# A change to a kernel

A Trainium2 kernel in raw Bass. Each change is traced through the code before it is run; then its result is given, and at the end why.

## The kernel

This version passes the check below. Parts that the changes do not touch are left out, as marked.

~~~python
import concourse.bass as bass
from concourse import mybir
from contextlib import ExitStack
def fsmn_ternary_layer(nc, x_in, W1_in, b1_in, W2_in, b2_in, mw_in, w_in, alpha_in, bias_in,
                       ident_in, tapsum_in, out):
    f32 = mybir.dt.float32
    f32r = mybir.dt.float32r
    ALU = mybir.AluOpType
    ACT = mybir.ActivationFunctionType
    AX = mybir.AxisListType
    B, S, D = x_in.shape
    TAPS = mw_in.shape[0] - 1
    P = 128
    KH = D // P
    TILES = B * S // P
    CH = 4
    N = CH * P
    CHUNKS = TILES // CH
    CPB = CHUNKS // B
    L = 32
    Q = P // L
    NB = S // L
    LAGS = (TAPS + L - 2) // L + 1
    LEAD = LAGS - 1
    G = KH * L
    GS = 4
    SLOTS = 4
    USES = G // GS // SLOTS
    RUN = LAGS * L
    WROW = P
    assert L - 1 + RUN <= WROW
    C_TAPS, C_TAIL, C_SUM, C_MW0, C_B1, C_ALL = 0, TAPS, 2 * TAPS, 2 * TAPS + 1, 2 * TAPS + 2, 2 * TAPS + 3
    EPS = 1e-5
    WARM = 16
    FIRST = 3
    THRESH = 0.7 / (D * D)
    x_dram = x_in.rearrange("b (t p) c -> p (b t) c", p=P)
    out_dram = out.rearrange("b (t p) c -> p (b t) c", p=P)
    taps_dram = nc.dram_tensor("padded_taps", [Q, G, WROW], f32, kind="Internal")
    ctx = ExitStack()
    with ctx:
        def sb(name, shape, dt=f32):
            return ctx.enter_context(nc.sbuf_tensor(name, shape, dt))
        def sem(name):
            return ctx.enter_context(nc.semaphore(name))
        x = sb("x", [P, TILES, D])
        p = sb("p", [P, G, B, LEAD + NB])
        runs = sb("runs", [P, G, RUN])
        T = [sb(f"T{s}", [P, GS, LAGS, Q, L]) for s in range(SLOTS)]
        y = sb("y", [P, G, B * NB])
        yT0 = p[:, 0:L, :, :].rearrange("p g b n -> p (g b n)")[:, 0:B * S]
        yT1 = [sb(f"yT1_{j}", [P, N]) for j in range(2)]
        xn = [sb(f"xn{j}", [P, CH, D]) for j in range(2)]
        hi = [[sb(f"hi{j}{h}", [P, N], f32r) for h in range(KH)] for j in range(2)]
        lo = [[sb(f"lo{j}{h}", [P, N], f32r) for h in range(KH)] for j in range(2)]
        ffn = [sb(f"ffn{u}", [P, 2 * D]) for u in range(2)]
        stats = [sb(f"stats{j}", [P, CH, 6]) for j in range(2)]
        meanvar = [sb(f"meanvar{j}", [P, CH, 2]) for j in range(2)]
# ... lines 59 to 66 left out
        ones = sb("ones", [P, P])
        tapsum = sb("tapsum", [TAPS + 2, C_ALL])
        mw = sb("mw", [TAPS + 2, D])
        W1 = sb("W1", [P, KH, D])
        W2 = sb("W2", [P, KH, D])
        W1h, W1l = sb("W1h", [P, KH, D], f32r), sb("W1l", [P, KH, D], f32r)
        W2h, W2l = sb("W2h", [P, KH, D], f32r), sb("W2l", [P, KH, D], f32r)
        w, tern = (ffn[u][:, :].rearrange("p (h d) -> p h d", h=KH) for u in range(2))
        wneg = yT1[0][:, :].rearrange("p (h d) -> p h d", h=KH)
        wabs = sb("wabs", [P, 1])
        warm = sb("warm", [P, 1])
        wT = sb("wT", [P, KH, D], f32r)
        delta = sb("delta", [P, 2])
        alpha = sb("alpha", [P, 1])
        biases = sb("biases", [P, 2, D])
        taps = sb("taps", [P, KH, C_ALL])
        wpad = sb("wpad", [P, KH, WROW])
        xsums = sb("xsums", [P, KH, CHUNKS])
        xsum = sb("xsum", [P, KH, B])
# ... lines 86 to 88 left out
        constT = sb("constT", [P, KH, B, P])
        tail = sb("tail", [P, KH, TAPS])
        biasrow = sb("biasrow", [P, D])
        rows = sb("rows", [P, B, D])
        edge = sb("edge", [TAPS, D])
        def bank(name):
            return ctx.enter_context(nc.psum_tensor(name, [P, N], f32))
        xT_ps = [bank(f"xT_ps{h}") for h in range(KH)]
        pT_ps = [bank(f"pT_ps{h}") for h in range(KH)]
        o_ps = [bank(f"o_ps{u}") for u in range(2)]
        y_ps = [bank(f"y_ps{u}") for u in range(2)]
# ... lines 100 to 105 left out
        zeroed = sem("zeroed")
# ... lines 107 to 110 left out
        runs_loaded = sem("runs_loaded")
        T_built = [sem(f"T_built{s}") for s in range(SLOTS)]
        stats_done, agg_done, var_done, std_done = sem("stats_done"), sem("agg_done"), sem("var_done"), sem("std_done")
        rinv_done, newt_done, newt2_done, rstd_done = sem("rinv_done"), sem("newt_done"), sem("newt2_done"), sem("rstd_done")
# ... lines 115 to 119 left out
        pT_mm = [sem(f"pT_mm{h}") for h in range(KH)]
        p_done = [sem(f"p_done{h}") for h in range(KH)]
        o_mm = [sem(f"o_mm{u}") for u in range(2)]
        o_taken = [sem(f"o_taken{u}") for u in range(2)]
        ffn_added = [sem(f"ffn_added{u}") for u in range(2)]
        xsum_done, total_mm, const_a, const_done = sem("xsum_done"), sem("total_mm"), sem("const_a"), sem("const_done")
        constT_done, tail_done, rows_mm, edge_mm = sem("constT_done"), sem("tail_done"), sem("rows_mm"), sem("edge_mm")
        biasrow_done, rows_done, edge_done, rows_added, edge_added = (
            sem("biasrow_done"), sem("rows_done"), sem("edge_done"), sem("rows_added"), sem("edge_added"))
        y_mm = [sem(f"y_mm{u}") for u in range(2)]
        y_done = [sem(f"y_done{u}") for u in range(2)]
        first_half_used = sem("first_half_used")
        yT0_done, yT1_done = sem("yT0_done"), sem("yT1_done")
        yhi_done = [sem(f"yhi_done{h}") for h in range(KH)]
        ylo_done = [sem(f"ylo_done{h}") for h in range(KH)]
        out_done = [sem(f"out_done{u}") for u in range(2)]
        out_stored = sem("out_stored")
        ds = bass.ds
        chunk_tiles = lambda k, first=0, count=CH: ds(k * CH + first, count)
        turn = lambda k: k + 2
        block = ctx.enter_context(nc.Block())
        def build_T(engine, s, q, use):
            rows_q = slice(q * L, (q + 1) * L)
            engine.tensor_copy(T[s][rows_q, :, :, q, :],
                               runs[rows_q, ds(use * (SLOTS * GS) + s * GS, GS), :].rearrange("p g (l j) -> p g l j", j=L)
                               ).then_inc(T_built[s], 1)
        @block.sync
        def _(sp):
            def load_x(k):
                sp.dma_start(x[:, k * CH:(k + 1) * CH, :], x_dram[:, k * CH:(k + 1) * CH, :]).then_inc(x_loaded[k], 16)
            for u in range(2):
                sp.dma_start(x[:, 2 * u:2 * u + 2, :], x_dram[:, 2 * u:2 * u + 2, :]).then_inc(x0_loaded[u], 16)
            sp.dma_start(W1[:, :, :], W1_in.rearrange("(h p) c -> p h c", p=P)).then_inc(W1_loaded, 16)
            sp.dma_start(ident[:, :], ident_in).then_inc(ident_loaded, 16)
            load_x(1)
            sp.dma_start(w, w_in.rearrange("(h p) d -> p h d", p=P)).then_inc(w_loaded, 16)
            sp.dma_start(mw[0:TAPS + 1, :], mw_in).then_inc(mw_loaded, 16)
            sp.dma_start(mw[TAPS + 1:TAPS + 2, :], b1_in.rearrange("(a c) -> a c", a=1)).then_inc(mw_loaded, 16)
            sp.dma_start(tapsum[:, :], tapsum_in).then_inc(mw_loaded, 16)
            load_x(2)
            sp.dma_start(alpha[:, :], alpha_in.partition_broadcast(P)).then_inc(small_loaded, 16)
            sp.dma_start(biases[:, 0, :], b2_in.partition_broadcast(P)).then_inc(small_loaded, 16)
            sp.dma_start(biases[:, 1, :], bias_in.partition_broadcast(P)).then_inc(small_loaded, 16)
            for k in range(3, CHUNKS // 2):
                load_x(k)
            sp.wait_ge(wpad_done, 1)
            for q in range(Q):
                sp.dma_start(taps_dram[q, :, :].rearrange("(h r) x -> r h x", h=KH),
                             wpad[q * L:(q + 1) * L, :, :]).then_inc(taps_stored, 16)
            for k in range(CHUNKS // 2, CHUNKS):
                load_x(k)
            sp.wait_ge(taps_stored, 16 * Q)
            for q in range(Q):
                sp.dma_start(runs[q * L:(q + 1) * L, :, :],
                             bass.AP(tensor=taps_dram, offset=q * G * WROW, ap=[[1, L], [WROW, G], [1, RUN]])
                             ).then_inc(runs_loaded, 16)
            sp.dma_start(W2[:, :, :], W2_in.rearrange("(h p) c -> p h c", p=P)).then_inc(W2_loaded, 16)
            def store(k, u):
                sp.wait_ge(out_done[u], k + 1)
                sp.dma_start(out_dram[:, chunk_tiles(k, 2 * u, 2), :], x[:, chunk_tiles(k, 2 * u, 2), :]
                             ).then_inc(out_stored, 16)
            with sp.Fori(0, CHUNKS - 1) as k:
                for u in range(2):
                    store(k, u)
            store(CHUNKS - 1, 0)
            for t in range(2):
                sp.wait_ge(out_done[1], CHUNKS + t)
                sp.dma_start(out_dram[:, TILES - 2 + t, :], x[:, TILES - 2 + t, :]).then_inc(out_stored, 16)
            sp.wait_ge(out_stored, 16 * (2 * CHUNKS + 1))
        @block.gpsimd
        def _(pool):
            nc.gpsimd.memset(ones[:, :], 1.0).then_inc(zeroed, 1)
            nc.gpsimd.memset(wpad[:, :, :], 0.0).then_inc(zeroed, 1)
            nc.gpsimd.memset(p[:, :, :, 0:LEAD], 0.0).then_inc(zeroed, 1)
            for s in range(SLOTS):
                if s == SLOTS - 1:
                    pool.wait_ge(W1h_done, 1)
                    nc.gpsimd.tensor_tensor(W1l[:, :, :], W1[:, :, :], W1h[:, :, :].bitcast(f32),
                                            ALU.subtract).then_inc(W1l_done, 1)
                nc.gpsimd.memset(T[s][:, :, :, :, :], 0.0).then_inc(zeroed, 1)
            pool.wait_ge(delta_done, 2)
            nc.gpsimd.tensor_scalar(wneg, w, delta[:, 1:2], None, ALU.is_lt).then_inc(wneg_done, 1)
            pool.wait_ge(zeroed, 2)
            pool.wait_ge(taps_done, 1)
            nc.gpsimd.tensor_copy(wpad[:, :, L - 1:L - 1 + TAPS], taps[:, :, 0:TAPS]).then_inc(wpad_done, 1)
            pool.wait_ge(small_loaded, 16 * 3)
            nc.gpsimd.tensor_tensor(biasrow[:, :], biases[:, 0, :], biases[:, 1, :], ALU.add).then_inc(biasrow_done, 1)
            def add_ffn(k):
                for u in range(2):
                    pool.wait_ge(o_taken[u], k + 1)
                    at = x[:, chunk_tiles(k, 2 * u, 2), :]
                    nc.gpsimd.tensor_tensor(at, at, ffn[u][:, :].rearrange("p (t c) -> p t c", t=2),
                                            ALU.add).then_inc(ffn_added[u], 1)
            with pool.Fori(0, CHUNKS - 1) as k:
                add_ffn(k)
            pool.wait_ge(rows_done, 1)
            for b in range(B):
                with pool.Fori(0, 2 * CPB) as k:
                    at = x[:, ds(k * 2 + b * (2 * 2 * CPB), 2), :]
                    pool.wait_ge(ffn_added[1], CHUNKS - 1)
                    nc.gpsimd.tensor_tensor(at, at, rows[:, b:b + 1, :].to_broadcast([P, 2, D]),
                                            ALU.add).then_inc(rows_added, 1)
            pool.wait_ge(edge_done, 1)
            pool.wait_ge(rows_added, 2 * CHUNKS)
            for b in range(B):
                at = x[0:TAPS, b * CPB * CH, :]
                if b:
                    pool.wait_ge(edge_added, b)
                nc.gpsimd.tensor_tensor(at, at, edge[:, :], ALU.add).then_inc(edge_added, 1)
            add_ffn(CHUNKS - 1)
            def y_low(k, j):
                pool.wait_ge(yhi_done[0], k + 1)
                nc.gpsimd.tensor_tensor(lo[j][0][:, :], yT0[:, ds(k * N, N)], hi[j][0][:, :].bitcast(f32),
                                        ALU.subtract).then_inc(ylo_done[0], 1)
            with pool.Fori(0, CHUNKS // 2) as i:
                for j in range(2):
                    y_low(2 * i + j, j)
        @block.scalar
        def _(act):
            def root(n, j, tiles=slice(0, CH)):
                act.wait_ge(var_done, n)
                nc.scalar.activation(std[j][:, tiles], var[j][:, tiles], ACT.Sqrt).then_inc(std_done, 1)
            def normalise_tile(k, j, t):
                return nc.scalar.activation(xn[j][:, t, :], x[:, k * CH + t, :], ACT.Identity,
                                            bias=shift[j][:, t:t + 1], scale=rstd[j][:, t:t + 1])
            def normalise(k, j, reused):
                act.wait_ge(shift_done, turn(k))
                if reused:
                    act.wait_ge(xT_mm[KH - 1], k - 1)
                for t in range(CH):
                    last = normalise_tile(k, j, t)
                last.then_inc(xn_done, 1)
            def x_high(k, j, reused):
                for h in range(KH):
                    act.wait_ge(xT_mm[h], k + 1)
                    if reused and h == 0:
                        act.wait_ge(o_mm[1], k - 1)
                    nc.scalar.activation(hi[j][h][:, :], xT_ps[h][:, :], ACT.Copy,
                                         accum_out=xsums[:, h, ds(k, 1)]).then_inc(hi_done[h], 1)
            def take_ffn(k):
                for u in range(2):
                    act.wait_ge(o_mm[u], k + 1)
                    act.wait_ge(ffn_added[u], k)
                    nc.scalar.activation(ffn[u][:, :], o_ps[u][:, :], ACT.Copy,
                                         scale=alpha[:, 0:1]).then_inc(o_taken[u], 1)
            act.wait_ge(zeroed, 1)
            nc.scalar.activation(warm[:, :], ones[:, 0:1], ACT.Sqrt)
            root(1, 0, slice(0, 2))
            act.wait_ge(W1_loaded, 16)
            nc.scalar.activation(W1h[:, :, :], W1[:, :, :], ACT.Copy).then_inc(W1h_done, 1)
            root(2, 0, slice(2, CH))
            def normalise_first(k, j):
                act.wait_ge(shift_done, turn(k) if k else 1)
                if k >= 2:
                    act.wait_ge(xT_mm[KH - 1], k - 1)
                for t in range(2):
                    normalise_tile(k, j, t).then_inc(xn_first[0], 1)
            normalise_first(0, 0)
            act.wait_ge(w_loaded, 16)
            nc.scalar.activation(wneg, w, ACT.Abs, accum_out=wabs[:, 0:1]).then_inc(wabs_done, 1)
            x_high(0, 0, False)
            root(turn(1), 1)
            normalise_first(1, 1)
            x_high(1, 1, False)
            act.wait_ge(wT_mm, 1)
            nc.scalar.activation(wT[:, :, :], y_ps[1][:, :].rearrange("p (h o) -> p h o", h=KH),
                                 ACT.Copy).then_inc(wT_done, 1)
            root(turn(2), 0)
            normalise_first(2, 0)
            act.wait_ge(small_loaded, 16 * 3)
            take_ffn(0)
            def first_phase(k, j, more=2):
                if more >= 2:
                    root(turn(k + 2), j)
                if more >= 1:
                    x_high(k + 1, 1 - j, True)
                if more >= 2:
                    normalise(k + 2, j, True)
                take_ffn(k)
            first_phase(1, 1)
            with act.Fori(1, CHUNKS // 2 - 1) as i:
                for j in range(2):
                    first_phase(2 * i + j, j)
            first_phase(CHUNKS - 2, 0, more=1)
            act.wait_ge(W2_loaded, 16)
            nc.scalar.activation(W2h[:, :, :], W2[:, :, :], ACT.Copy).then_inc(W2h_done, 1)
            def take_y(i, s):
                act.wait_ge(y_mm[s % 2], i * (SLOTS // 2) + s // 2 + 1)
                nc.scalar.activation(y[:, ds(i * (SLOTS * GS) + s * GS, GS), :],
                                     y_ps[s % 2][:, :].rearrange("p (g n) -> p g n", g=GS),
                                     ACT.Copy).then_inc(y_done[s % 2], 1)
            def y_high_first(k, j):
                act.wait_ge(yT0_done, k + 1)
                nc.scalar.activation(hi[j][0][:, :], yT0[:, ds(k * N, N)], ACT.Copy).then_inc(yhi_done[0], 1)
            def y_high_second(k, j):
                act.wait_ge(yT1_done, k + 1)
                nc.scalar.activation(hi[j][1][:, :], yT1[j][:, :], ACT.Copy).then_inc(yhi_done[1], 1)
            with act.Fori(0, USES - 1) as i:
                for s in range(SLOTS):
                    take_y(i, s)
            take_ffn(CHUNKS - 1)
            for s in range(SLOTS):
                if s == 2:
                    for j in range(2):
                        act.wait_ge(o_mm[1], j + CHUNKS - 1)
                        y_high_first(j, j)
                take_y(USES - 1, s)
            for j in range(2):
                y_high_second(j, j)
            with act.Fori(1, CHUNKS // 2) as i:
                for j in range(2):
                    k = 2 * i + j
                    act.wait_ge(first_half_used, k - 1)
                    y_high_first(k, j)
                    act.wait_ge(o_mm[1], k + CHUNKS - 1)
                    y_high_second(k, j)
        @block.vector
        def _(dve):
            V = nc.vector
            def tile_statistics(k, j, tiles):
                for t in tiles:
                    V.bn_stats(stats[j][:, t, :], x[:, k * CH + t, :]).then_inc(stats_done, 1)
            def aggregate(k, j, tiles):
                dve.wait_ge(stats_done, k * CH + tiles[-1] + 1)
                for t in tiles:
                    last = V.bn_aggr(meanvar[j][:, t, :], stats[j][:, t, :])
                last.then_inc(agg_done, 1)
            def variance(n, j, tiles=slice(0, CH)):
                dve.wait_ge(agg_done, n)
                V.tensor_scalar(var[j][:, tiles], meanvar[j][:, tiles, 1], EPS, None, ALU.add).then_inc(var_done, 1)
            def statistics(k, j):
                dve.wait_ge(x_loaded[k], 16)
                tile_statistics(k, j, range(CH))
                aggregate(k, j, range(CH))
                variance(turn(k), j)
            def invert(n, j, tiles=slice(0, CH)):
                dve.wait_ge(std_done, n)
                V.reciprocal(rinv[j][:, tiles], std[j][:, tiles]).then_inc(rinv_done, 1)
            def newton_a(n, j, tiles=slice(0, CH)):
                dve.wait_ge(rinv_done, n)
                V.scalar_tensor_tensor(newt[j][:, tiles], rinv[j][:, tiles], -0.5, rinv[j][:, tiles],
                                       ALU.mult, ALU.mult).then_inc(newt_done, 1)
            def newton_b(n, j, tiles=slice(0, CH)):
                dve.wait_ge(newt_done, n)
                V.tensor_tensor(newt2[j][:, tiles], newt[j][:, tiles], var[j][:, tiles], ALU.mult).then_inc(newt2_done, 1)
            def newton_c(n, j, tiles=slice(0, CH)):
                dve.wait_ge(newt2_done, n)
                V.scalar_tensor_tensor(rstd[j][:, tiles], newt2[j][:, tiles], 1.5, rinv[j][:, tiles],
                                       ALU.add, ALU.mult).then_inc(rstd_done, 1)
            def shifts(n, j, tiles=slice(0, CH)):
                dve.wait_ge(rstd_done, n)
                V.scalar_tensor_tensor(shift[j][:, tiles], meanvar[j][:, tiles, 0], -1.0, rstd[j][:, tiles],
                                       ALU.mult, ALU.mult).then_inc(shift_done, 1)
            def x_low(k, j, h):
                dve.wait_ge(hi_done[h], k + 1)
                V.tensor_tensor(lo[j][h][:, :], xT_ps[h][:, :], hi[j][h][:, :].bitcast(f32),
                                ALU.subtract).then_inc(lo_done[h], 1)
            def to_filter_layout(k, h):
                dve.wait_ge(pT_mm[h], k + 1)
                dst = p[:, h * L:(h + 1) * L, ds(k // CPB, 1), ds((k % CPB) * (N // L) + LEAD, N // L)]
                V.transpose(dst.rearrange("p r b n -> p (b n) r"),
                            pT_ps[h][:, :].rearrange("p (n i) -> p n i", i=L)[:, :, ::-1]).then_inc(p_done[h], 1)
            def normalise_rest(k, j):
                dve.wait_ge(shift_done, turn(k))
                if k >= 2:
                    dve.wait_ge(xT_mm[KH - 1], k - 1)
                for t in range(2, CH):
                    V.tensor_scalar(xn[j][:, t, :], x[:, k * CH + t, :], rstd[j][:, t:t + 1], shift[j][:, t:t + 1],
                                    ALU.mult, ALU.add).then_inc(xn_first[1], 1)
            a, b = slice(0, 2), slice(2, CH)
            dve.wait_ge(x0_loaded[0], 16)
# ... lines 391 to 408 left out
            def invert_fully(k, j):
                invert(turn(k), j)
                newton_a(turn(k), j)
                newton_b(turn(k), j)
                newton_c(turn(k), j)
                shifts(turn(k), j)
            statistics(1, 1)
            dve.wait_ge(wsum_mm, 1)
            V.tensor_scalar(delta[:, 0:1], y_ps[1][:, 0:1], THRESH, None, ALU.mult).then_inc(delta_done, 1)
            V.tensor_scalar(delta[:, 1:2], y_ps[1][:, 0:1], -THRESH, None, ALU.mult).then_inc(delta_done, 1)
            x_low(0, 0, 0)
            x_low(0, 0, 1)
            invert_fully(1, 1)
            normalise_rest(1, 1)
            dve.wait_ge(taps_mm, 1)
            V.tensor_copy(taps[:, :, :], y_ps[0][:, 0:KH * C_ALL].rearrange("p (h c) -> p h c", h=KH)).then_inc(taps_done, 1)
            dve.wait_ge(wneg_done, 1)
            V.scalar_tensor_tensor(tern, w, delta[:, 0:1], wneg, ALU.is_gt, ALU.subtract).then_inc(tern_done, 1)
            to_filter_layout(0, 0)
            dve.wait_ge(x_loaded[2], 16)
# ... lines 429 to 437 left out
            def first_phase(k, j, more=2):
                if more >= 2:
                    statistics(k + 2, j)
                to_filter_layout(k, 0)
                if more >= 2:
                    invert(turn(k + 2), j)
                to_filter_layout(k, 1)
                if more >= 2:
                    newton_a(turn(k + 2), j)
                    newton_b(turn(k + 2), j)
                    newton_c(turn(k + 2), j)
                    shifts(turn(k + 2), j)
                if more >= 1:
                    x_low(k + 1, 1 - j, 0)
                    x_low(k + 1, 1 - j, 1)
            for k in range(1, CHUNKS - 2):
                first_phase(k, k % 2)
            dve.wait_ge(runs_loaded, 16 * Q)
            dve.wait_ge(zeroed, 3 + SLOTS)
            def build_slot(s, i):
                for q in range(Q):
                    build_T(V, s, q, i)
            build_slot(0, 0)
            first_phase(CHUNKS - 2, 0, more=1)
            build_slot(1, 0)
            V.tensor_reduce(xsum[:, :, :], xsums[:, :, :].rearrange("p h (b k) -> p h b k", b=B),
                            axis=AX.X, op=ALU.add).then_inc(xsum_done, 1)
            first_phase(CHUNKS - 1, 1, more=0)
            V.tensor_tensor(b1sum[:, :], taps[:, :, C_B1], taps[:, :, C_SUM], ALU.mult).then_inc(const_a, 1)
            for h in range(KH):
                last = V.tensor_scalar(tail[:, h, :], taps[:, h, C_TAIL:C_TAIL + TAPS], taps[:, h, C_B1:C_B1 + 1], None, ALU.mult)
            last.then_inc(tail_done, 1)
            dve.wait_ge(total_mm, 1)
            for h in range(KH):
                V.scalar_tensor_tensor(total[:, h, :], taps[:, h, C_B1:C_B1 + 1].to_broadcast([P, B]), float(S),
                                       xT_ps[0][:, B * h:B * h + B], ALU.mult, ALU.add).then_inc(const_a, 1)
            dve.wait_ge(const_a, 1 + KH)
            for h in range(KH):
                V.tensor_scalar(const[:, h, :], total[:, h, :], taps[:, h, C_MW0:C_MW0 + 1], b1sum[:, h:h + 1],
                                ALU.mult, ALU.add).then_inc(const_done, 1)
            dve.wait_ge(const_done, KH)
            V.tensor_copy(constT[:, :, :, :], const[:, :, :].unsqueeze(3).to_broadcast([P, KH, B, P])).then_inc(constT_done, 1)
            dve.wait_ge(rows_mm, 1)
            dve.wait_ge(biasrow_done, 1)
            for b in range(B):
                last = V.tensor_tensor(rows[:, b, :], xT_ps[1][:, b * D:(b + 1) * D], biasrow[:, :], ALU.add)
            last.then_inc(rows_done, 1)
            dve.wait_ge(edge_mm, 1)
            V.tensor_copy(edge[:, :], pT_ps[0][0:TAPS, 0:D]).then_inc(edge_done, 1)
            def from_filter_layout(dst, k, h):
                src = y[:, h * L:(h + 1) * L, ds(k * (N // L), N // L)].rearrange("p r n -> p n r")
                return V.transpose(dst.rearrange("p (n i) -> p n i", i=L), src)
            for s in range(2, SLOTS):
                build_slot(s, 0)
            def rebuild_slot(i, s):
                dve.wait_ge(y_mm[s % 2], (i - 1) * (SLOTS // 2) + s // 2 + 1)
                build_slot(s, i)
            assert USES // KH + 1 == USES - 1
            with dve.Fori(1, USES - 1) as i:
                for s in range(SLOTS):
                    rebuild_slot(i, s)
            dve.wait_ge(W2h_done, 1)
            V.tensor_tensor(W2l[:, :, :], W2[:, :, :], W2h[:, :, :].bitcast(f32), ALU.subtract).then_inc(W2l_done, 1)
            for u in range(2):
                dve.wait_ge(y_done[u], G // GS // KH // 2)
            for s in range(SLOTS):
                rebuild_slot(USES - 1, s)
                for k in range(s * CHUNKS // SLOTS, (s + 1) * CHUNKS // SLOTS):
                    from_filter_layout(yT0[:, ds(k * N, N)], k, 0).then_inc(yT0_done, 1)
            for u in range(2):
                dve.wait_ge(y_done[u], G // GS // 2)
            def y_transposed(k, j):
                if k >= 2:
                    dve.wait_ge(ylo_done[1], k - 1)
                from_filter_layout(yT1[j][:, :], k, 1).then_inc(yT1_done, 1)
            def y_low(k, j):
                dve.wait_ge(yhi_done[1], k + 1)
                V.tensor_tensor(lo[j][1][:, :], yT1[j][:, :], hi[j][1][:, :].bitcast(f32),
                                ALU.subtract).then_inc(ylo_done[1], 1)
            def finish(k, u):
                dve.wait_ge(o_mm[u], k + CHUNKS + 1)
                at = x[:, chunk_tiles(k, 2 * u, 2), :]
                V.tensor_tensor(at, out_ps[k % 2][u][:, :].rearrange("p (t c) -> p t c", t=2), at,
                                ALU.add).then_inc(out_done[u], 1)
            for k in range(2):
                y_transposed(k, k)
                y_low(k, k)
            y_transposed(2, 0)
            dve.wait_ge(rows_added, 2 * CHUNKS)
            dve.wait_ge(edge_added, B)
            for k in range(CHUNKS - 1):
                finish(k, 0)
                if k + 3 < CHUNKS:
                    y_transposed(k + 3, (k + 3) % 2)
                finish(k, 1)
                if k + 2 < CHUNKS:
                    y_low(k + 2, k % 2)
            for u in range(2):
                dve.wait_ge(ffn_added[u], CHUNKS)
            finish(CHUNKS - 1, 0)
            for t in range(2):
                dve.wait_ge(o_mm[1], 2 * CHUNKS + t)
                at = x[:, TILES - 2 + t, :]
                V.tensor_tensor(at, last_ps[:, :] if t else out_ps[(CHUNKS - 1) % 2][1][:, 0:D], at,
                                ALU.add).then_inc(out_done[1], 1)
        @block.tensor
        def _(pe):
            mm = nc.tensor.matmul
            def transposes(k, j):
                pe.wait_ge(xn_done, k - FIRST + 1)
                for h in range(KH):
                    pe.wait_ge(lo_done[h], k)
                    for t in range(CH):
                        last = nc.tensor.transpose(xT_ps[h][:, t * P:(t + 1) * P], xn[j][:, t, h * P:(h + 1) * P], ident[:, :])
                    last.then_inc(xT_mm[h], 1)
            def project(k, j, halves=range(KH)):
                for h in halves:
                    pe.wait_ge(p_done[h], k)
                    hs = slice(h * P, (h + 1) * P)
                    for d in range(KH):
                        if h == 0:
                            pe.wait_ge(hi_done[d], k + 1)
                        mm(pT_ps[h][:, :], W1h[:, d, hs], hi[j][d][:, :], start=(d == 0), stop=False)
                        mm(pT_ps[h][:, :], W1l[:, d, hs], hi[j][d][:, :], start=False, stop=False)
                    for d in range(KH):
                        if h == 0:
                            pe.wait_ge(lo_done[d], k + 1)
                        last = mm(pT_ps[h][:, :], W1h[:, d, hs], lo[j][d][:, :], start=False, stop=(d == KH - 1))
                    last.then_inc(pT_mm[h], 1)
            def feed_forward(k, j, pairs=range(2)):
                for u in pairs:
                    pe.wait_ge(o_taken[u], k)
                    for t in range(2):
                        cols = slice((2 * u + t) * P, (2 * u + t + 1) * P)
                        for d in range(KH):
                            mm(o_ps[u][:, t * D:(t + 1) * D], hi[j][d][:, cols], wT[:, d, :], start=(d == 0), stop=False)
                            last = mm(o_ps[u][:, t * D:(t + 1) * D], lo[j][d][:, cols], wT[:, d, :],
                                      start=False, stop=(d == KH - 1))
                    last.then_inc(o_mm[u], 1)
            pe.wait_ge(zeroed, 1)
            for _ in range(WARM):
                mm(y_ps[1][:, 0:P], ones[:, :], ones[:, :], start=True, stop=True)
            pe.wait_ge(ident_loaded, 16)
            def first_transposes(k, j):
                for t in (0, 2, 1, 3):
                    pe.wait_ge(xn_first[t // 2], 2 * k + t % 2 + 1)
                    for h in range(KH):
                        if t == 0 and k > 0:
                            pe.wait_ge(lo_done[h], k)
                        last = nc.tensor.transpose(xT_ps[h][:, t * P:(t + 1) * P], xn[j][:, t, h * P:(h + 1) * P], ident[:, :])
                        if t == CH - 1:
                            last.then_inc(xT_mm[h], 1)
# ... lines 590 to 598 left out
            def first_phase(k, j):
                project(k, j)
                transposes(k + 1, 1 - j)
                feed_forward(k, j)
# ... lines 603 to 628 left out
            def filter_slot(i, s):
                pe.wait_ge(T_built[s], Q * (i + 1))
                pe.wait_ge(y_done[s % 2], i * (SLOTS // 2) + s // 2)
                for g in range(GS):
                    for lag in range(LAGS):
                        moving = p[:, ds(i * (SLOTS * GS) + s * GS + g, 1), :, LEAD - lag:LEAD - lag + NB]
                        last = mm(y_ps[s % 2][:, g * B * NB:(g + 1) * B * NB], T[s][:, g, lag, :, :].rearrange("p q j -> p (q j)"),
                                  moving.rearrange("p g b n -> p (g b) n"), start=(lag == 0), stop=(lag == LAGS - 1))
                last.then_inc(y_mm[s % 2], 1)
            pe.wait_ge(taps_done, 1)
            for h in range(KH):
                pe.wait_ge(p_done[h], CHUNKS)
            pe.wait_ge(zeroed, 3 + SLOTS)
            filter_slot(0, 0)
            pe.wait_ge(W2_loaded, 16)
            pe.wait_ge(constT_done, 1)
            pe.wait_ge(tail_done, 1)
            for b in range(B):
                for h in range(KH):
                    last = mm(xT_ps[1][:, b * D:(b + 1) * D], constT[:, h, b, :], W2[:, h, :], start=(h == 0), stop=(h == KH - 1))
            last.then_inc(rows_mm, 1)
            for h in range(KH):
                last = mm(pT_ps[0][0:TAPS, 0:D], tail[:, h, :], W2[:, h, :], start=(h == 0), stop=(h == KH - 1))
            last.then_inc(edge_mm, 1)
            for s in range(1, SLOTS):
                filter_slot(0, s)
            with pe.Fori(1, USES - 1) as i:
                for s in range(SLOTS):
                    filter_slot(i, s)
            feed_forward(CHUNKS - 1, 1)
            for s in range(SLOTS):
                filter_slot(USES - 1, s)
            pe.wait_ge(W2l_done, 1)
            pe.wait_ge(rows_done, 1)
            def output_half(k, j, h, reused=True, final=False):
                pe.wait_ge(yhi_done[h], k + 1)
                pe.wait_ge(ylo_done[h], k + 1)
                for u in range(2):
                    if h == 0 and reused:
                        pe.wait_ge(out_done[u], k - 1)
                    for t in range(2):
                        cols = slice((2 * u + t) * P, (2 * u + t + 1) * P)
                        alone = final and u == 1 and t == 1
                        dst = last_ps[:, :] if alone else out_ps[j][u][:, t * D:(t + 1) * D]
                        mm(dst, hi[j][h][:, cols], W2h[:, h, :], start=(h == 0 and (t == 0 or alone)), stop=False,
                           skip_group_check=True)
                        mm(dst, hi[j][h][:, cols], W2l[:, h, :], start=False, stop=False, skip_group_check=True)
# ... lines 676 to 696 left out
_INS = ["L0_attn_input_data", "L0_attn_W1", "L0_attn_bias1", "L0_attn_W2", "L0_attn_bias2",
        "L0_attn_memory_weights", "L0_ffn_weight", "L0_ffn_alpha", "L0_ffn_bias"]
def _constants(taps):
    import numpy as np
    m = np.zeros((taps + 2, 2 * taps + 3), np.float32)
# ... lines 702 to 711 left out
def kernel(**inputs):
# ... lines 713 to 718 left out
    for name, a in [(n, inputs[n]) for n in _INS] + list(consts.items()):
        a = np.ascontiguousarray(a)
        arrays[f"in_{name}_dram"] = a
        args.append(nc.dram_tensor(f"in_{name}_dram", a.shape, mybir.dt.from_np(a.dtype), kind="ExternalInput").ap())
    shape = inputs["L0_attn_input_data"].shape
    args.append(nc.dram_tensor("out_dram", shape, mybir.dt.float32, kind="ExternalOutput").ap())
# ... lines 725 to 728 left out
~~~

## The check

Each version is built for the chip and then run in the instruction-level simulator with its race detector on. The run must end, and the outputs must be finite and agree with the reference within bounds. A version can fail by a data race, a semaphore race, a deadlock, NaN or inf, wrong values, a read of memory that it has not written, or a refusal by the build. The simulator fills memory that was never written with NaN and refuses most reads of bytes that still belong to an earlier tile. The race detector takes semaphore waits and drains, with what follows from them, as order. Queue order serves between TensorE's matmuls and transposes, except in the row-tile case below; on another engine it does not order a compute instruction's write after an earlier compute instruction's read, whatever the distance. It also counts as data races, when nothing orders them, two engines on one PSUM bank and 32-partition quadrant, reads included; two matmuls from different row tiles of one tiling mode into one bank and quadrant; and two Pool instructions in which different Q7 cores both read or both write the same 16 partitions, the cores being counted from each operand's start partition. A wait on an engine's compute instruction covers its earlier compute instructions. Most reads of SBUF or PSUM bytes last written under another tensor's name are refused, padding included.

## Change 1, to the kernel above

~~~diff
--- before.py
+++ after.py
@@ -20,15 +20,17 @@
     L = 32
     Q = P // L
     NB = S // L
-    LAGS = (TAPS + L - 2) // L + 1
+    LAGS = 2
+    LATE = TAPS - 1 - L
     LEAD = LAGS - 1
     G = KH * L
     GS = 4
+    DVE_Q = 3
     SLOTS = 4
     USES = G // GS // SLOTS
     RUN = LAGS * L
-    WROW = P
-    assert L - 1 + RUN <= WROW
+    WROW = RUN + L
+    assert 0 <= LATE < L
     C_TAPS, C_TAIL, C_SUM, C_MW0, C_B1, C_ALL = 0, TAPS, 2 * TAPS, 2 * TAPS + 1, 2 * TAPS + 2, 2 * TAPS + 3
     EPS = 1e-5
     WARM = 16
@@ -47,9 +49,10 @@
         p = sb("p", [P, G, B, LEAD + NB])
         runs = sb("runs", [P, G, RUN])
         T = [sb(f"T{s}", [P, GS, LAGS, Q, L]) for s in range(SLOTS)]
+        ends = sb("ends", [P, KH, B * NB, LATE])
+        late = sb("late", [P, KH, B * NB, LATE])
         y = sb("y", [P, G, B * NB])
-        yT0 = p[:, 0:L, :, :].rearrange("p g b n -> p (g b n)")[:, 0:B * S]
-        yT1 = [sb(f"yT1_{j}", [P, N]) for j in range(2)]
+        yT = [p[:, h * L:(h + 1) * L, :, :].rearrange("p g b n -> p (g b n)")[:, 0:B * S] for h in range(KH)]
         xn = [sb(f"xn{j}", [P, CH, D]) for j in range(2)]
         hi = [[sb(f"hi{j}{h}", [P, N], f32r) for h in range(KH)] for j in range(2)]
         lo = [[sb(f"lo{j}{h}", [P, N], f32r) for h in range(KH)] for j in range(2)]
@@ -72,7 +75,7 @@
         W1h, W1l = sb("W1h", [P, KH, D], f32r), sb("W1l", [P, KH, D], f32r)
         W2h, W2l = sb("W2h", [P, KH, D], f32r), sb("W2l", [P, KH, D], f32r)
         w, tern = (ffn[u][:, :].rearrange("p (h d) -> p h d", h=KH) for u in range(2))
-        wneg = yT1[0][:, :].rearrange("p (h d) -> p h d", h=KH)
+        wneg = y[:, 0:KH * D // (B * NB), :].rearrange("p (h e) n -> p h (e n)", h=KH)
         wabs = sb("wabs", [P, 1])
         warm = sb("warm", [P, 1])
         wT = sb("wT", [P, KH, D], f32r)
@@ -129,7 +132,10 @@
         y_mm = [sem(f"y_mm{u}") for u in range(2)]
         y_done = [sem(f"y_done{u}") for u in range(2)]
         first_half_used = sem("first_half_used")
-        yT0_done, yT1_done = sem("yT0_done"), sem("yT1_done")
+        ends_done = [sem(f"ends_done{h}") for h in range(KH)]
+        late_done = sem("late_done")
+        turned = [sem(f"turned{h}") for h in range(KH)]
+        yT_done = [sem(f"yT_done{h}") for h in range(KH)]
         yhi_done = [sem(f"yhi_done{h}") for h in range(KH)]
         ylo_done = [sem(f"ylo_done{h}") for h in range(KH)]
         out_done = [sem(f"out_done{u}") for u in range(2)]
@@ -138,11 +144,14 @@
         chunk_tiles = lambda k, first=0, count=CH: ds(k * CH + first, count)
         turn = lambda k: k + 2
         block = ctx.enter_context(nc.Block())
-        def build_T(engine, s, q, use):
+        def build_T(copy, s, q, use):
             rows_q = slice(q * L, (q + 1) * L)
-            engine.tensor_copy(T[s][rows_q, :, :, q, :],
-                               runs[rows_q, ds(use * (SLOTS * GS) + s * GS, GS), :].rearrange("p g (l j) -> p g l j", j=L)
-                               ).then_inc(T_built[s], 1)
+            copy(T[s][rows_q, :, :, q, :],
+                 runs[rows_q, ds(use * (SLOTS * GS) + s * GS, GS), :].rearrange("p g (l j) -> p g l j", j=L)
+                 ).then_inc(T_built[s], 1)
+        def add_late(engine, h, k):
+            first = yT[h][:, ds(k * N, N)].rearrange("p (n i) -> p n i", i=L)[:, :, 0:LATE]
+            engine.tensor_tensor(first, first, late[:, h, ds(k * (N // L), N // L), :], ALU.add).then_inc(yT_done[h], 1)
         @block.sync
         def _(sp):
             def load_x(k):
@@ -191,6 +200,7 @@
             nc.gpsimd.memset(ones[:, :], 1.0).then_inc(zeroed, 1)
             nc.gpsimd.memset(wpad[:, :, :], 0.0).then_inc(zeroed, 1)
             nc.gpsimd.memset(p[:, :, :, 0:LEAD], 0.0).then_inc(zeroed, 1)
+            nc.gpsimd.memset(late[:, :, :, :], 0.0).then_inc(zeroed, 1)
             for s in range(SLOTS):
                 if s == SLOTS - 1:
                     pool.wait_ge(W1h_done, 1)
@@ -229,10 +239,15 @@
             add_ffn(CHUNKS - 1)
             def y_low(k, j):
                 pool.wait_ge(yhi_done[0], k + 1)
-                nc.gpsimd.tensor_tensor(lo[j][0][:, :], yT0[:, ds(k * N, N)], hi[j][0][:, :].bitcast(f32),
+                nc.gpsimd.tensor_tensor(lo[j][0][:, :], yT[0][:, ds(k * N, N)], hi[j][0][:, :].bitcast(f32),
                                         ALU.subtract).then_inc(ylo_done[0], 1)
-            with pool.Fori(0, CHUNKS // 2) as i:
+            for j in range(2):
+                y_low(j, j)
+            pool.wait_ge(yT_done[1], 2)
+            with pool.Fori(1, CHUNKS // 2) as i:
                 for j in range(2):
+                    pool.wait_ge(turned[1], 2 * i + j + 1)
+                    add_late(nc.gpsimd, 1, 2 * i + j)
                     y_low(2 * i + j, j)
         @block.scalar
         def _(act):
@@ -262,6 +277,12 @@
                     act.wait_ge(ffn_added[u], k)
                     nc.scalar.activation(ffn[u][:, :], o_ps[u][:, :], ACT.Copy,
                                          scale=alpha[:, 0:1]).then_inc(o_taken[u], 1)
+            def take_ends(k):
+                for h in range(KH):
+                    act.wait_ge(p_done[h], k + 1)
+                    nc.scalar.activation(ends[:, h, ds(k * (N // L), N // L), :],
+                                         pT_ps[h][:, :].rearrange("p (n i) -> p n i", i=L)[:, :, L - LATE:L],
+                                         ACT.Copy).then_inc(ends_done[h], 1)
             act.wait_ge(zeroed, 1)
             nc.scalar.activation(warm[:, :], ones[:, 0:1], ACT.Sqrt)
             root(1, 0, slice(0, 2))
@@ -286,6 +307,7 @@
                                  ACT.Copy).then_inc(wT_done, 1)
             root(turn(2), 0)
             normalise_first(2, 0)
+            take_ends(0)
             act.wait_ge(small_loaded, 16 * 3)
             take_ffn(0)
             def first_phase(k, j, more=2):
@@ -295,12 +317,14 @@
                     x_high(k + 1, 1 - j, True)
                 if more >= 2:
                     normalise(k + 2, j, True)
+                take_ends(k)
                 take_ffn(k)
             first_phase(1, 1)
             with act.Fori(1, CHUNKS // 2 - 1) as i:
                 for j in range(2):
                     first_phase(2 * i + j, j)
             first_phase(CHUNKS - 2, 0, more=1)
+            take_ends(CHUNKS - 1)
             act.wait_ge(W2_loaded, 16)
             nc.scalar.activation(W2h[:, :, :], W2[:, :, :], ACT.Copy).then_inc(W2h_done, 1)
             def take_y(i, s):
@@ -309,14 +333,22 @@
                                      y_ps[s % 2][:, :].rearrange("p (g n) -> p g n", g=GS),
                                      ACT.Copy).then_inc(y_done[s % 2], 1)
             def y_high_first(k, j):
-                act.wait_ge(yT0_done, k + 1)
-                nc.scalar.activation(hi[j][0][:, :], yT0[:, ds(k * N, N)], ACT.Copy).then_inc(yhi_done[0], 1)
+                act.wait_ge(yT_done[0], k + 1)
+                nc.scalar.activation(hi[j][0][:, :], yT[0][:, ds(k * N, N)], ACT.Copy).then_inc(yhi_done[0], 1)
             def y_high_second(k, j):
-                act.wait_ge(yT1_done, k + 1)
-                nc.scalar.activation(hi[j][1][:, :], yT1[j][:, :], ACT.Copy).then_inc(yhi_done[1], 1)
+                act.wait_ge(yT_done[1], k + 1)
+                nc.scalar.activation(hi[j][1][:, :], yT[1][:, ds(k * N, N)], ACT.Copy).then_inc(yhi_done[1], 1)
+            def build(i, s):
+                if i is not None:
+                    act.wait_ge(y_mm[s % 2], (i - 1) * (SLOTS // 2) + s // 2 + 1)
+                for q in range(DVE_Q, Q):
+                    build_T(nc.scalar.copy, s, q, 0 if i is None else i)
+            for s in range(2, SLOTS):
+                build(None, s)
             with act.Fori(0, USES - 1) as i:
                 for s in range(SLOTS):
                     take_y(i, s)
+                    build(i + 1, s)
             take_ffn(CHUNKS - 1)
             for s in range(SLOTS):
                 if s == 2:
@@ -453,10 +485,10 @@
             for k in range(1, CHUNKS - 2):
                 first_phase(k, k % 2)
             dve.wait_ge(runs_loaded, 16 * Q)
-            dve.wait_ge(zeroed, 3 + SLOTS)
+            dve.wait_ge(zeroed, 4 + SLOTS)
             def build_slot(s, i):
-                for q in range(Q):
-                    build_T(V, s, q, i)
+                for q in range(DVE_Q if i or s >= 2 else Q):
+                    build_T(V.tensor_copy, s, q, i)
             build_slot(0, 0)
             first_phase(CHUNKS - 2, 0, more=1)
             build_slot(1, 0)
@@ -484,51 +516,72 @@
             last.then_inc(rows_done, 1)
             dve.wait_ge(edge_mm, 1)
             V.tensor_copy(edge[:, :], pT_ps[0][0:TAPS, 0:D]).then_inc(edge_done, 1)
-            def from_filter_layout(dst, k, h):
+            def add_late_tap(h, m):
+                tap = taps[:, h, L + 1 + m:L + 2 + m]
+                per_batch = lambda a: a[:, h, :, :].rearrange("p (b n) i -> p b n i", b=B)
+                src = per_batch(ends)[:, :, 0:NB - 2, LATE - 1 - m:LATE]
+                dst = per_batch(late)[:, :, 2:NB, 0:m + 1]
+                if m == LATE - 1:
+                    dve.wait_ge(ends_done[h], CHUNKS)
+                    V.tensor_scalar(dst, src, tap, None, ALU.mult).then_inc(late_done, 1)
+                else:
+                    dve.wait_ge(late_done, h * LATE + LATE - 1 - m)
+                    V.scalar_tensor_tensor(dst, src, tap, dst, ALU.mult, ALU.add).then_inc(late_done, 1)
+            def from_filter_layout(h, k):
                 src = y[:, h * L:(h + 1) * L, ds(k * (N // L), N // L)].rearrange("p r n -> p n r")
-                return V.transpose(dst.rearrange("p (n i) -> p n i", i=L), src)
-            for s in range(2, SLOTS):
-                build_slot(s, 0)
+                V.transpose(yT[h][:, ds(k * N, N)].rearrange("p (n i) -> p n i", i=L), src).then_inc(turned[h], 1)
+            def add_late_here(h, k):
+                dve.wait_ge(turned[h], k + 1)
+                add_late(V, h, k)
             def rebuild_slot(i, s):
                 dve.wait_ge(y_mm[s % 2], (i - 1) * (SLOTS // 2) + s // 2 + 1)
                 build_slot(s, i)
-            assert USES // KH + 1 == USES - 1
-            with dve.Fori(1, USES - 1) as i:
+            for s in range(2, SLOTS):
+                build_slot(s, 0)
+            late_taps = [(h, m) for h in range(KH) for m in reversed(range(LATE))]
+            for i in range(1, USES - 1):
                 for s in range(SLOTS):
                     rebuild_slot(i, s)
+                    for h, m in late_taps[:2]:
+                        add_late_tap(h, m)
+                    late_taps = late_taps[2:]
             dve.wait_ge(W2h_done, 1)
             V.tensor_tensor(W2l[:, :, :], W2[:, :, :], W2h[:, :, :].bitcast(f32), ALU.subtract).then_inc(W2l_done, 1)
             for u in range(2):
                 dve.wait_ge(y_done[u], G // GS // KH // 2)
+            dve.wait_ge(late_done, KH * LATE)
             for s in range(SLOTS):
                 rebuild_slot(USES - 1, s)
-                for k in range(s * CHUNKS // SLOTS, (s + 1) * CHUNKS // SLOTS):
-                    from_filter_layout(yT0[:, ds(k * N, N)], k, 0).then_inc(yT0_done, 1)
+                chunks = range(s * CHUNKS // SLOTS, (s + 1) * CHUNKS // SLOTS)
+                for k in chunks:
+                    from_filter_layout(0, k)
+                for k in chunks:
+                    add_late_here(0, k)
             for u in range(2):
                 dve.wait_ge(y_done[u], G // GS // 2)
-            def y_transposed(k, j):
-                if k >= 2:
-                    dve.wait_ge(ylo_done[1], k - 1)
-                from_filter_layout(yT1[j][:, :], k, 1).then_inc(yT1_done, 1)
             def y_low(k, j):
                 dve.wait_ge(yhi_done[1], k + 1)
-                V.tensor_tensor(lo[j][1][:, :], yT1[j][:, :], hi[j][1][:, :].bitcast(f32),
+                V.tensor_tensor(lo[j][1][:, :], yT[1][:, ds(k * N, N)], hi[j][1][:, :].bitcast(f32),
                                 ALU.subtract).then_inc(ylo_done[1], 1)
             def finish(k, u):
                 dve.wait_ge(o_mm[u], k + CHUNKS + 1)
                 at = x[:, chunk_tiles(k, 2 * u, 2), :]
                 V.tensor_tensor(at, out_ps[k % 2][u][:, :].rearrange("p (t c) -> p t c", t=2), at,
                                 ALU.add).then_inc(out_done[u], 1)
-            for k in range(2):
-                y_transposed(k, k)
-                y_low(k, k)
-            y_transposed(2, 0)
+            from_filter_layout(1, 0)
+            add_late_here(1, 0)
+            from_filter_layout(1, 1)
+            add_late_here(1, 1)
+            y_low(0, 0)
+            from_filter_layout(1, 2)
+            y_low(1, 1)
+            from_filter_layout(1, 3)
             dve.wait_ge(rows_added, 2 * CHUNKS)
             dve.wait_ge(edge_added, B)
             for k in range(CHUNKS - 1):
                 finish(k, 0)
-                if k + 3 < CHUNKS:
-                    y_transposed(k + 3, (k + 3) % 2)
+                if k + 4 < CHUNKS:
+                    from_filter_layout(1, k + 4)
                 finish(k, 1)
                 if k + 2 < CHUNKS:
                     y_low(k + 2, k % 2)
@@ -552,7 +605,8 @@
                     last.then_inc(xT_mm[h], 1)
             def project(k, j, halves=range(KH)):
                 for h in halves:
-                    pe.wait_ge(p_done[h], k)
+                    if not isinstance(k, int) or k > 0:
+                        pe.wait_ge(ends_done[h], k)
                     hs = slice(h * P, (h + 1) * P)
                     for d in range(KH):
                         if h == 0:
@@ -638,7 +692,7 @@
             pe.wait_ge(taps_done, 1)
             for h in range(KH):
                 pe.wait_ge(p_done[h], CHUNKS)
-            pe.wait_ge(zeroed, 3 + SLOTS)
+            pe.wait_ge(zeroed, 4 + SLOTS)
             filter_slot(0, 0)
             pe.wait_ge(W2_loaded, 16)
             pe.wait_ge(constT_done, 1)
~~~

### Trace

1. Hunks in order.
 - Constants: `LAGS = 2`, `LATE = TAPS - 1 - L`, `DVE_Q = 3`, `WROW = RUN + L`.
 - Buffers: `ends` and `late` are new; `yT[h]` are two views of `p`; the `yT1` tensors are gone; `wneg` is a view of `y`.
 - Semaphores: `ends_done`, `late_done`, `turned`, `yT_done`.
 - Helpers: `build_T` takes a copy function; `add_late` adds into `yT[h]`.
 - Pool: a `late` memset, so `zeroed` ends at 8; `add_late` for half 1, chunks 2 and up.
 - ACT: `take_ends` reads `pT_ps[h]`; `build` writes `T[s]` for q = 3.
 - DVE: fewer quarters per slot, late taps, transposes into `yT`.
 - PE: `project` waits on `ends_done` instead of `p_done`; `zeroed` waits become `4 + SLOTS`.

2. Shapes. `ffn` is [P, 2D] and takes a 512-column bank, so D = 256, KH = 2 and G = 64. `y_ps` holds GS * B * NB = 512, so B * NB = 128, B * S = 4096, CHUNKS = 8 and USES = 4. `rows_mm` puts B * D in one bank, so B is at most 2. TAPS is not printed.

3. Does the reduced Toeplitz plus late taps give the same filter? `T` at partition 31-i, lag l, column j holds `wpad[31-i+32l+j]`, which is tap 32l+j-i. Its largest index is 31+63 = 94, below WROW = 96. Lag 2 needs tap 64+j-i; with tap 33+m this gives i = 31+j-m for j = 0..m. `ends` index i-(L-LATE) is LATE-1-m+j, which matches the slice `LATE - 1 - m:LATE`. The destination is `2:NB`, `0:m + 1`, and the tap column is `L + 1 + m`. The first tap of each half (m = LATE-1) writes the whole LATE width, and blocks 0 and 1 keep the memset zero. The arithmetic is right.

4. Are all late taps issued? The loop i = 1, 2 has 4 slots with two taps each, 16 in all. `dve.wait_ge(late_done, KH * LATE)` needs 2*LATE, so LATE up to 8 finishes. TAPS is unseen, so this stays a condition, with no sign against it. `late_done` at h=1, m=LATE-2 waits for LATE+1, the count after the first tap of h=1.

5. Does `T_built[s]` reach its counts with two engines? At use 0, slots 0 and 1 get 4 from DVE; slots 2 and 3 get 3 from DVE and 1 from `build(None, s)`. Uses 1 to 3 get 3 + 1, the ACT part from `build(i + 1, s)` for i = 0..2. PE waits for 4(i+1), the full sum, and no increment of the next use comes before `y_mm`. No substitution is possible.

6. ACT reads `runs` and overwrites `T[2]`, `T[3]` with no wait on `runs_loaded` or `zeroed`. Before `build(None, 2)`, ACT passes `take_ends(7)`, which waits for `p_done[h]` at 8. DVE reaches that in `first_phase(CHUNKS - 1, 1, more=0)`, after `dve.wait_ge(runs_loaded, 16 * Q)` and `dve.wait_ge(zeroed, 4 + SLOTS)`. That chain orders both.

7. `wneg` in `y`: 512/128 = 4 groups give [P, 2, 256], as before. Its last reader is the `tern` instruction; after its own write of `wneg`, ACT writes `y` only in `take_y`, after `act.wait_ge(wT_mm, 1)`, whose matmul is taken to need `tern` (partly left out).

8. `yT` over `p`: one half of `p` is 32*2*65 = 4160 elements and 4096 are used, so each view stays in its half. `yT[0]` is written after `y_done[u]` at 4, when uses 0 and 1 are complete; `yT[1]` after 8, when all slots are. `late` is complete by `late_done`, and Pool sees that through `turned[1]`.

9. `yT_done[1]` comes from DVE for k = 0, 1, then from Pool. `pool.wait_ge(yT_done[1], 2)` orders the two writers. Pool k = 2 needs `turned[1]` at 3, given before `finish(0, 0)`; k = 7 needs 8, given in the k = 3 trip. `y_low(k + 2)` on DVE then waits `yhi_done[1]`, which follows Pool's add. No cycle appears.

10. `take_ends` in the steady phase, k = 3: ACT waits `p_done[h]` at 4, so DVE has finished reading that bank. PE's `project(4)` waits `ends_done[h]` at 4 before it writes the bank. ACT's earlier `root` and `x_high` come before `take_ends`, so DVE is not held back. This span is ordered.

11. The last trip, k = 7. `take_ends(CHUNKS - 1)` reads `pT_ps[0]` on ACT after `p_done[0]` reaches 8. No `project(8)` exists to wait for `ends_done[0]` at 8. What next writes that bank? PE does: `mm(pT_ps[0][0:TAPS, 0:D], tail[:, h, :], W2[:, h, :], ...)`.

12. Which waits stand before that matmul? From the `taps_done` wait on: `taps_done` (DVE), `p_done[h]` at CHUNKS (DVE), `zeroed` (Pool), `T_built[0]` at 4 (all DVE at use 0), `y_done[0]` at 0 (already met), `W2_loaded` (SP), `constT_done` and `tail_done` (DVE). DVE's path to `constT_done` goes through `xsum`, `total_mm` and `const_done`; it has no wait on `ends_done`. DVE waits for `ends_done[h]` only in `add_late_tap`, which comes after the `edge_mm` copy in its own program.

13. Could another ACT semaphore carry the order? After `take_ends(7)`, ACT raises `W2h_done`, `T_built[2]`, `T_built[3]`, `y_done`, in the loop `T_built[s]` of every slot, later `o_taken` and the y semaphores. DVE waits for `W2h_done` after the edge copy. PE waits for `T_built[2]` after the edge matmul. Lines 603 to 628 are left out; they are unchanged, so they cannot name `ends_done`, and the rest of the verdict does not lean on them.

14. So the old pair (DVE read, then `p_done` at 8, then PE write) was closed, and the new reader of `pT_ps[0]` shares only that starting signal. The ACT read and the PE write on quadrants 0 and up have no path between them. DVE's `V.tensor_copy(edge[:, :], pT_ps[0][0:TAPS, 0:D])` is a second unordered access of the same bank. The Trainium skill's PSUM page makes any two of these engines on one bank and quadrant a collision, reads included. On a typical schedule a filter slot lies between, but the detector goes by order, not time.

15. Remaining places. `nc.scalar.copy` is a ScalarE operation on SBUF. Space: `runs` and `T` shrink by 8 KiB each and `yT1` by 4 KiB, against 2*LATE KiB added, so there is no pressure for LATE up to 8. The late `scalar_tensor_tensor` has three free dimensions; the Trainium skill does not settle that limit for this operation.

16. Weighing: filter values, counts and the `yT` reuse hold. The fault found is the unordered last `take_ends` read of `pT_ps[0]` against the edge matmul and the edge copy, present on every schedule as a missing order. A build refusal over operand dimensions would come first but has little support. The forecast is a data race on the PSUM bank.

Verdict before the run: it fails with a data race (chance of passing: 12 in 100).

### Result

The version was refused by the build.

~~~text
AssertionError: scalar_tensor_tensor: in0 lowers to [[1792, 128], [448, 2], [7, 62], [1, 6]], which has 3 free dimensions of more than one element; the compiler back end takes at most two besides the partition dimension (contiguous dimensions merge: slice or rearrange the operand so that they do, or issue one scalar_tensor_tensor per outer index) (the compiler back end: "ScalarTensorTensor instruction requires 2D or 3D inputs")
  line 779, in kernel: fsmn_ternary_layer(nc, *args)
  line 368, in fsmn_ternary_layer: @block.vector
  line 546, in _: add_late_tap(h, m)
  line 529, in add_late_tap: V.scalar_tensor_tensor(dst, src, tap, dst, ALU.mult, ALU.add).then_inc(late_done, 1)
~~~

## Trying a fix

Step 15 noticed three free dimensions but left the limit open. In add_late_tap the in0 operand is src, first sent to scalar_tensor_tensor at m = 5. Its pattern holds B = 2 batches (step 448 = 64 * 7), NB - 2 = 62 blocks (step 7 = LATE) and m + 1 = 6 columns. The batch slice skips two blocks and 6 is below 7, so nothing merges, and the build takes two free dimensions. The change's per_batch slices brought this in. At m = 6 the columns and blocks merge, and the `tensor_scalar` stands. The repair needs one scalar_tensor_tensor per batch, with late_done still raised once per tap. The missing order of steps 11 to 14 on pT_ps[0] also needs PE to wait for both ends_done counts.

~~~diff
--- before.py
+++ after.py
@@ -527,5 +527,8 @@
                 else:
                     dve.wait_ge(late_done, h * LATE + LATE - 1 - m)
-                    V.scalar_tensor_tensor(dst, src, tap, dst, ALU.mult, ALU.add).then_inc(late_done, 1)
+                    for batch in range(B):
+                        last = V.scalar_tensor_tensor(dst[:, batch, :, :], src[:, batch, :, :], tap,
+                                                      dst[:, batch, :, :], ALU.mult, ALU.add)
+                    last.then_inc(late_done, 1)
             def from_filter_layout(h, k):
                 src = y[:, h * L:(h + 1) * L, ds(k * (N // L), N // L)].rearrange("p r n -> p n r")
@@ -693,4 +696,5 @@
             for h in range(KH):
                 pe.wait_ge(p_done[h], CHUNKS)
+                pe.wait_ge(ends_done[h], CHUNKS)
             pe.wait_ge(zeroed, 4 + SLOTS)
             filter_slot(0, 0)
~~~

Each scalar_tensor_tensor now has at most two free dimensions. The batches are disjoint, and an increment on the second covers the first, so late_done still ends at 14. The ends_done waits put ACT's last reads before the edge matmul and, through edge_mm, before the DVE copy. ACT reaches take_ends(7) without needing a later PE filter slot, so no cycle appears. The left-out lines and any refusal hidden behind this one remain the risk. Chance of passing: 80 in 100.

The patched version passed the check.

The run confirms that the build and the check accept the patched version, which was not run on a chip. Splitting per batch cures the refusal. No run tested the `ends_done` wait alone. The first try says PE "needs" both counts, yet the edge matmul writes only `pT_ps[0]`: by the printed lines `ends_done[0]` is enough, and the wait could stand after `filter_slot(0, 0)`. The patch also orders that slot after ACT's last `take_ends`, an order that the slot does not need.

## Why change 1 failed

The limit comes from the build's message: an operand of `scalar_tensor_tensor` may have at most two free dimensions of more than one element once contiguous ones have merged. Before the change no late tap existed. The filter ran wholly through the Toeplitz matmuls, and the printed `scalar_tensor_tensor` calls took small or two-dimensional operands.

On a chip. The build refuses this version, so no program exists and nothing reaches a chip.

The trace in hindsight. Step 15 met the deciding operand, "The late `scalar_tensor_tensor` has three free dimensions", and let it go without settling whether the build takes it. Step 16 then gave a build refusal "little support", with no argument for why the operand would be accepted.

Step 2 left B at "at most 2"; with B = 1 the operand would fit, so the split by `per_batch` matters only at B = 2, which the message confirms.

The race of steps 11 to 14 is likely real by the printed waits, but was not run, as the build stopped first. The patched version does not have it: `pe.wait_ge(ends_done[h], CHUNKS)` now stands before the edge matmul. Step 4's condition holds: 14 taps fit the 16 places.

To carry over. When a change adds a `scalar_tensor_tensor` on sliced views, count each operand's free dimensions after merging, with the slice bounds of every trip; more than two of more than one element that cannot merge are refused by the build, before any race is reached.
